# A change to a kernel

A Trainium2 kernel in raw Bass. Each change is traced through the code before it is run; then its result is given, and at the end why.

## The kernel

This version passes the check below. Parts that the changes do not touch are left out, as marked.

~~~python
import math
from contextlib import ExitStack
import concourse.bass as bass
from concourse import mybir
ALU = mybir.AluOpType
ACT = mybir.ActivationFunctionType
AX = mybir.AxisListType
F32 = mybir.dt.float32
F16 = mybir.dt.float16
I32 = mybir.dt.int32
U8 = mybir.dt.uint8
BF16 = mybir.dt.bfloat16
ds = bass.ds
P = 128
EPS = 1e-5
PAD_DST = 30000
FAR = 20000.0
NEVER = 4.0e6
def build(nc, x, src, dst, rel, w_rel_t, b_rel_col, b_rel_row, w_ih_t, b_ih_col, b_hh_col, w1_t, b1_col, w2_t, b2_col,
          w3_t, b3_row, wr_row, br_one, f1, f1_col, f2, f2_row, out):
    N, D = x.shape
    E = src.shape[0]
    H = f1.shape[1]
    KC = D // P
    HC = H // P
    NB = -(-N // P)
    SIZES = (4, 4, 4, 4, 4, 3, 2)
    NS = len(SIZES)
    LAST = N - (NB - 1) * P
    TE = -(-E // P)
    TC = -(-(TE + 4) // P)
    TW = TC * P
    RQ = 8
    NSEL = max(1, int(0.5 * N)) - 1
    W = 2 * D
    HOT = 6
    A = 2 * NB
    CENTER = NB * P // 2
    OR = 6
    RR = 4
    KR, MORE_KEYS = 9, 7
    KEYS_ON = KR + MORE_KEYS
    NK = 8
    WIDE = 10
    GRAIN = 32
    KEYS = WIDE * A
    SLOT_PRICE = 0.09
    BITS = 4
    CAND = 1 << BITS
    ROUNDS = 32 // BITS
    SHARE = 5
    SCALE = 64.0
    AB = 8
    GT = 2
    PASSES = -(-TE // GT)
# ... lines 56 to 58 left out
    def blocks(s):
        return SIZES[s]
    def start_of(s):
        return sum(SIZES[:s])
    def super_of(b):
        return max(s for s in range(NS) if start_of(s) <= b)
    def reach(n, far=4.0):
        if n >= N:
            return TE, TE
        p = math.sqrt(n / N)
        middle, dev = E * p / P, far * math.sqrt(E * p * (1 - p)) / P
        return max(0, math.floor(middle - dev)), min(TE, math.ceil(middle + dev))
    def first_tile(b):
        return reach(b * P)[0]
    def end_tile(b):
        return reach((b + 1) * P)[1]
    TH = 4 * round(end_tile(HOT - 1) / 4)
    COLD = first_tile(HOT)
    NQ = -(-(TE - COLD) // 4)
    FIRST_BURSTS, LATER_BURST = 14, 7
    PAUSES = [4 * i for i in range(1, FIRST_BURSTS + 1)]
# ... lines 80 to 84 left out
        def moved(n, sign):
            d = n * P / E
            return max(0.0, d + sign * 3.3 * math.sqrt(d * (1 - d) / E))
# ... lines 88 to 90 left out
        before = N * (high ** 2 - max(0.0, high - moved(-i, 1)) ** 2)
# ... lines 92 to 114 left out
    def slots_of(nodes):
        return max(b for _, b in nodes) - min(a for a, _ in nodes)
    def widened(made):
        spare = NK * P - sum(slots_of(nodes) for _, _, nodes in made)
        assert spare >= 0
        while spare:
            before = spare
            for _, _, nodes in made:
                a, b = nodes[-1]
                if spare and b - a < WIDE and b == max(z for _, z in nodes) and slots_of(nodes) < P:
                    nodes[-1] = (a, b + 1)
                    spare -= 1
            assert spare < before
        return made
# ... lines 129 to 143 left out
    WINS = riffled(widened(windows()))
    NWIN = len(WINS)
    SLOT0 = [sum(slots_of(nodes) for _, _, nodes in WINS[:j]) for j in range(NWIN)]
    TILES = []
    for j, (t, c, nodes) in enumerate(WINS):
        base = SLOT0[j] - min(a for a, _ in nodes)
        TILES += [(t + i, base + a, base + b) for i, (a, b) in enumerate(nodes)]
    OFFSET = {t + i: a for t, _, nodes in WINS for i, (a, _) in enumerate(nodes)}
    WIDTH = {t: hi - lo for t, lo, hi in TILES}
# ... lines 153 to 166 left out
    PARTS = [part for j in range(NWIN) for part in cut(j)]
    HALVES = [[(p, max(lo, x), min(hi, y)) for p, (lo, hi) in enumerate(PARTS) if x < hi and y > lo] for _, x, y in TILES]
    FIRST_IN = [min(n for n in range(TH) if any(o == p for o, _, _ in HALVES[n])) for p in range(len(PARTS))]
    LAST_IN = [max(n for n in range(TH) if any(o == p for o, _, _ in HALVES[n])) for p in range(len(PARTS))]
    DONE = [max(LAST_IN[:p + 1]) for p in range(len(PARTS))]
    assert FIRST_IN == sorted(FIRST_IN) and all(DONE[p - 4] < FIRST_IN[p] for p in range(4, len(PARTS)))
    TICKS = [n for n in range(TH) if n % 4 == 3 or n in DONE]
    def ticked(n):
        return min(i for i, o in enumerate(TICKS) if o >= n) + 1
    def bank_wait(p):
        n = FIRST_IN[p]
        return n - 1 if n % 2 == 0 and n and (p < 4 or DONE[p - 4] < n - 1) else n
    def last_part(k):
        return max(p for p in range(len(PARTS)) if PARTS[p][0] < (k + 1) * P)
    REACH = [reach(n) for n in range(N + 1)]
    def spans():
        made, t = [], COLD
        for s in range(NS):
            end = REACH[min(N, (start_of(s) + blocks(s)) * P)][1]
            while t < end:
                base = max(HOT * P, min(n for n in range(N) if t < REACH[n + 1][1]))
                z = max(z for z in range(t + 1, end + 1) if max(n for n in range(N) if z - 1 >= REACH[n][0]) < base + P)
                if 0 < end - z < 5:
                    z = t + (end - t + 1) // 2
                made.append((base, t, z))
                t = z
        return made
    GW = spans()
    NG = len(GW)
    def span_of(t):
        return max(w for w in range(NG) if t >= GW[w][1])
    def own(w):
        return (GW[w + 1][0] if w + 1 < NG else N) - GW[w][0]
    def first_super(w):
        return super_of(GW[w][0] // P)
    def last_super(w):
        return super_of(min(NB - 1, (GW[w][0] + P - 1) // P))
    def spans_in(s):
        return [w for w in range(NG) if first_super(w) <= s <= last_super(w)]
    assert all(0 < own(w) <= P for w in range(NG)) and GW[0][0] == HOT * P and GW[-1][0] + P >= N
    def lowest(t):
        if t < TH:
            return GRAIN * min(b for b in range(HOT * P // GRAIN) if t < reach((b + 1) * GRAIN)[1] or (b + 1) * GRAIN == HOT * P)
        return GW[span_of(t)][0] if t < TE else 0
    def highest_hot(t):
        return GRAIN * (max(b for b in range(HOT * P // GRAIN) if t >= reach(b * GRAIN)[0]) + 1)
    def highest(t):
        if t < COLD:
            return highest_hot(t)
        return GW[span_of(t)][0] + P if t < GW[-1][1] else 2 * PAD_DST
    def segments(f, n):
        made = []
        for t in range(n):
            if made and made[-1][2] == f(t):
                made[-1][1] = t + 1
            else:
                made.append([t, t + 1, f(t)])
        return made
    LOWS = segments(lowest, TW)
    HIGHS = segments(highest, TW)
    OFFSETS = segments(lambda t: OFFSET[t], TH)
    WIDTHS = segments(lambda t: WIDTH[t], TH)
    N_CONSTS = 14
    N_BOUNDS = len(LOWS) + len(HIGHS) + len(OFFSETS) + len(WIDTHS)
    NH = super_of(HOT - 1) + 1
    def nodes_in(s, k):
        first, end = start_of(s) * P, min(start_of(s) + blocks(s), HOT) * P
        runs = [(lowest(t), highest_hot(t)) for t, x, y in TILES if x < (k + 1) * P and y > k * P]
        runs += [(k * P, (k + 1) * P)] if k < HOT else []
        made = []
        for lo, hi in sorted((max(first, lo), min(end, hi)) for lo, hi in runs):
            if lo < hi and made and lo <= made[-1][1]:
                made[-1] = (made[-1][0], max(hi, made[-1][1]))
            elif lo < hi:
                made.append((lo, hi))
        return made
    CHOSEN = [(s, k, lo, hi) for s in range(NH) for k in range(NK) for lo, hi in nodes_in(s, k)]
    SHORT = min([4] + [k for s, k, _, _ in CHOSEN if s])
    assert start_of(1) * P <= 512 and HOT <= start_of(2)
    CHUNKS = sorted((q, w) for w, (_, t, z) in enumerate(GW) for q in range((t - COLD) // 4, (z - 1 - COLD) // 4 + 1))
    FIRST_OF = {w: min(c for c, (_, o) in enumerate(CHUNKS) if o == w) for w in range(NG)}
    LAST_OF = {w: max(c for c, (_, o) in enumerate(CHUNKS) if o == w) for w in range(NG)}
    assert all(FIRST_OF[w] < LAST_OF[w] for w in range(NG))
    DONE_WITH = [max(c for c, (o, _) in enumerate(CHUNKS) if o == q) for q in range(NQ)]
    def tiles_of(c):
        q, w = CHUNKS[c]
        return (max(0, GW[w][1] - COLD - 4 * q), min(4, GW[w][2] - COLD - 4 * q))
    def quad_tiles(q):
        return min(4, TE - COLD - 4 * q)
    def landed_at(q):
        return sum(16 * quad_tiles(k) for k in range(q % RQ, q + 1, RQ))
    TURNS = PASSES * (HOT + NG) + 1
    def general_of(step):
        kind, i = step
        if kind == "hot":
            return i * P, P, i * 6 // (HOT + NG)
        return GW[i][0], own(i), (HOT + i) * 6 // (HOT + NG)
    HOMES = AB + 4 + NK - SHORT
    def free_behind(w):
        if w < AB + 4:
            return None
        if w < HOMES:
            return ("aggT", 1)
        return ("aggT", last_super(w - HOMES))
    with ExitStack() as ctx:
        def sb(name, shape, dt=F32):
            return ctx.enter_context(nc.sbuf_tensor(name, shape, dt))
        def sem(name):
            return ctx.enter_context(nc.semaphore(name))
        table = nc.dram_tensor("message_table", [2 * NB * P, W], F16).ap()
        X = sb("X", [P, NB, D])
        late = sb("late", [P, NB * D + 6 * 512 + HC * 512])
        Y = late[:, 0:NB * D].rearrange("p (t d) -> p t d", d=D)
        G = late[:, NB * D:NB * D + 6 * 512].rearrange("p (g n) -> p g n", g=6)
        big = late[:, NB * D + 6 * 512:NB * D + (6 + HC) * 512]
        T = late[:, 0:A * D].bitcast(F16).rearrange("p (a w) -> p a w", a=A)
        def both(t):
            return T.rearrange("p (r t) w -> p r t w", r=2)[:, :, t, :]
        assert A * D <= NB * D + (6 + HC) * 512
        half_a = sb("half_a", [P, KC * 3 * D + KC * H])
        WI = half_a[:, 0:KC * 3 * D].rearrange("p (c n) -> p c n", c=KC)
# ... lines 288 to 295 left out
        def n2T(s):
            return aggT if s == NS - 1 else fT
        def hidden_of(s):
            n = blocks(s) * P
            return G.rearrange("p g n -> p (g n)")[:, 0:HC * n].rearrange("p (c n) -> p c n", c=HC) if s == NS - 1 else hT
        def counts(k):
            half = half_a if k % 2 == 0 else half_b
            return half[:, 0:P * A // 2].bitcast(F16).rearrange("p (n a) -> p n a", a=A)
# ... lines 304 to 306 left out
        slot_row = half_a[:, 2 * TW + TH:2 * TW + TH + NK * P]
# ... lines 308 to 312 left out
        def pv(n, v=prep):
            return v[:, n * TW:(n + 1) * TW]
        src_i, dst_i, rel_i = pv(0, raw_i), pv(1, raw_i), pv(2, raw_i)
        dst_f, row_f = pv(3), pv(4)
        tmin_b = pv(5)
# ... lines 318 to 327 left out
        keyT = lists[:, TW:TW + TH]
# ... lines 329 to 333 left out
        def key_slot(t):
            i = t % KEYS_ON
            return oh_key[:, i * 512:(i + 1) * 512] if i < KR else spare_keys[i - KR]
# ... lines 337 to 340 left out
        iota16 = sb("iota16", [P, 512], F16)
# ... lines 342 to 344 left out
        WR = sb("WR", [P, 2, KC, D])
        more_sums = sb("more_sums", [P, NK - SHORT, D])
        def slot_sums(k):
            if k < SHORT:
                return fT[:, :, :].rearrange("p c n -> p (c n)")[:, k * D:(k + 1) * D]
            return more_sums[:, k - SHORT, :]
# ... lines 351 to 354 left out
        def agg(w):
            return sums_of[w % HOMES]
        chosen, used = {}, [0, 0]
        for i, (s, k, lo, hi) in enumerate(CHOSEN):
            home = (oh_key, oh_row)[s]
            chosen[i] = home[:, used[s]:used[s] + 2 * (hi - lo)].bitcast(F32)
            used[s] += 2 * (hi - lo)
        assert used[0] <= KR * 512 and used[1] <= RR * 4 * P
        def feat(t):
            return agg_ring[:, t % AB, :]
        bias_row = onehot[:, 0:4 * D].bitcast(F32)
        iota = sb("iota", [P, P])
        W1 = sb("W1", [P, KC, P])
        W2 = sb("W2", [P, P])
        W3 = sb("W3", [P, D])
        br_col = sb("br_col", [P, 4])
        bi = sb("bi", [P, 6])
        bh = sb("bh", [P, 6])
        bg = sb("bg", [P, 6])
        b1 = sb("b1", [P, 1])
        b2 = sb("b2", [P, 1])
# ... lines 376 to 380 left out
        ident = sb("ident", [P, P])
        ones = sb("ones", [P, P])
        pcol = sb("pcol", [P, 1])
        ones16 = sb("ones16", [P, P], F16)
        zeros16 = sb("zeros16", [P, P], F16)
        earlier = sb("earlier", [P, P], F16)
        st = sb("st", [P, 4, 6])
        mv = sb("mv", [P, NB, 2])
        ve = sb("ve", [P, NB])
        sd = sb("sd", [P, NB])
        rs = sb("rs", [P, NB])
        wcol = sb("wcol", [P, NB])
        tmm = sb("tmm", [P, 2, TC])
        slot_node = sb("slot_node", [P, NK])
        slot_own = sb("slot_own", [P, NK])
        bad = sb("bad", [P, 1])
        away = sb("away", [P, 3])
        plan = sb("plan", [1, 1], I32)
        g_rows = sb("g_rows", [P, GT, W], F16)
        g_hot = sb("g_hot", [P, GT, P], F16)
        pause_out = sb("pause_out", [P, 12, 4])
        g_index = sb("g_index", [P, GT], I32)
        mw = sb("mw", [P, NB])
        digits = sb("digits", [P, CAND], I32)
        digits_f = sb("digits_f", [P, ROUNDS, CAND])
        base = sb("base", [P, CAND], I32)
        shifted = sb("shifted", [P, ROUNDS, CAND], I32)
        flip = sb("flip", [P, CAND], I32)
        cand = sb("cand", [P, CAND], I32)
        cand_f = cand[:, :].bitcast(F32)
        tally = sb("tally", [P, CAND])
        digit = sb("digit", [P, 1], I32)
        found = sb("found", [P, 1], I32)
        found_f = found[:, :].bitcast(F32)
        sign = sb("sign", [P, 2], I32)
        pad_low = sb("pad_low", [P, 1])
        above = sb("above", [P, NB])
        n_above = sb("n_above", [P, 1])
        room = sb("room", [P, 1])
        equal = sb("equal", [P, NB], F16)
        shifts = [sb(f"shifts{i}", [P, 32 + NB]) for i in range(2)]
        equal_before = sb("equal_before", [P, NB], F16)
        AG = [ctx.enter_context(nc.psum_tensor(f"AG{i}", [P, 512], F32)) for i in range(2)]
        BIG = [ctx.enter_context(nc.psum_tensor(f"BIG{i}", [P, 512], F32)) for i in range(4)]
        SM = [ctx.enter_context(nc.psum_tensor(f"SM{i}", [P, 512], F32)) for i in range(2)]
        x_in = [sem(f"x_in{i}") for i in range(NS)]
        first_in = [sem(f"first_in{i}") for i in range(SIZES[0])]
        rel_in = sem("rel_in")
        summed = sem("summed")
        lows_done = sem("lows_done")
        edges_in = sem("edges_in")
# ... lines 432 to 435 left out
        consts = sem("consts")
        bounds_set = sem("bounds_set")
        ident_ready = sem("ident_ready")
# ... lines 439 to 444 left out
        sm_full = sem("sm_full")
# ... lines 446 to 478 left out
        big_items, sm_items, at = [], [], {}
        L2_BANKS = [SM[0], SM[1], AG[0], AG[1]]
        L2_ITEMS = NB
        def note(kind, key):
            lst = big_items if kind == "big" else sm_items
            at[(kind,) + key] = len(lst)
            lst.append(key)
        def down_parts(s):
            cuts = (0, 2, 4, 6, HC) if s < NS - 2 else (0, 3, 6, HC)
            return [range(a, z) for a, z in zip(cuts, cuts[1:])]
        steps_of = []
        PIECES = 25
        def piece(i):
            return range(A * i // PIECES, A * (i + 1) // PIECES)
        def bundles():
            fixed = []
            def downs(s, *js):
                return [("down", (s, j, h)) for j in js if s >= 0 and j < blocks(s) for h in range(len(down_parts(s)))]
            def hidden(s, lo, hi):
                return [("F1", (s, c)) for c in range(lo, hi)]
            def quarters(s, j, *pieces):
                return [("down", (s, j, h)) for h in pieces if s >= 0]
# ... lines 501 to 521 left out
        POINTS = {}
# ... lines 523 to 540 left out
        def chosen_time(s):
            return sum(hi - lo for o, _, lo, hi in CHOSEN if o == s) * KC * 4 / 2400
# ... lines 543 to 549 left out
            def land(q):
                while len(landed) <= q:
                    k = len(landed)
                    begin = max(landed[-1] if landed else 120.5, waited[k - RQ] + 3.0 if k >= RQ else 0.0)
                    landed.append(begin + 1.25 * quad_tiles(k) + (3.0 if k in PAUSES else 0.0))
                return landed[q]
# ... lines 556 to 588 left out
            def do(kind, s):
                nonlocal now
                starts.append(now)
                steps_of.append((kind, s))
                now += took(kind, s)
                ends[(kind, s)] = now
# ... lines 595 to 608 left out
            def blocked():
                w = CHUNKS[c][1]
                return LAST_OF[w] == c and free_behind(w) is not None and free_behind(w) not in ends
# ... lines 612 to 634 left out
        def other_orders():
            place = {step: i for i, step in enumerate(steps_of)}
            vector, scalar = [], []
            def ahead(i, lead, after=None):
                at_time = starts[i] - lead
                if after is not None:
                    at_time = max(at_time, starts[place[after] + 1])
                return at_time
            def late(end, *needed):
                return max(end, min([end + 8.0] + [starts[place[step]] - 4.0 for step in needed if step]))
            for t in range(TH):
                wait_at = place[("tile", t - t % 2)]
                vector.append((ahead(wait_at, 8.0, ("tile", t - KEYS_ON) if t >= KEYS_ON else None), 1, ("key", t)))
                if t % 4 == 0:
                    q = t // 4
                    i = place[("tile", max(0, t - 1))]
                    free = ("tile", 4 * (q - RR) + 3) if q >= RR else None
                    vector.append((ahead(i, 6.0, free), 0, ("rows", q)))
            for n in range(len(CHUNKS)):
                i = place[("chunk", max(0, n - 1))]
                vector.append((ahead(i, 5.0, ("chunk", n - OR) if n >= OR else None), 2, ("mask", n)))
            for i, (kind, s) in enumerate(steps_of):
# ... lines 657 to 700 left out
            def turn(s):
                for c in range(KC):
                    note("big", ("featT", s, c))
# ... lines 704 to 741 left out
        def share(s):
            return 1 if s == NS - 1 else 2
        def pairs(s):
            return -(-blocks(s) // 2)
        def pair(s, q):
            return min(2, blocks(s) - 2 * q)
        LISTS_AT, SLOTS_AT = 1, 2
        BIASES = {2: (0, 1), 4: (2, 3), 5: (4, 5, 6)}
# ... lines 750 to 754 left out
        for n, key in enumerate(big_items):
# ... lines 756 to 758 left out
        def _(sp):
            def load_x(s):
                lo, hi = start_of(s), min(start_of(s) + blocks(s), NB - 1)
                if hi > lo:
                    sp.dma_start(X[:, lo:hi, :], x[lo * P:hi * P, :].rearrange("(t p) d -> p t d", p=P)).then_inc(x_in[s], 16)
                if start_of(s) + blocks(s) == NB:
                    sp.wait_ge(pads_set, 1)
                    sp.dma_start(X[0:LAST, NB - 1, :], x[(NB - 1) * P:N, :]).then_inc(x_in[s], 16)
            for t in range(blocks(0)):
                sp.dma_start(X[:, t, :], x[t * P:(t + 1) * P, :]).then_inc(first_in[t], 16)
            load_x(1)
            full = E // P
            wide = full // P
            sp.wait_ge(pads_set, 4)
            for a, t in ((src, src_i), (dst, dst_i), (rel, rel_i)):
                t3 = t.rearrange("p (c e) -> p c e", c=TC)
                sp.dma_start(t3[:, 0:wide, :], a[0:wide * P * P].rearrange("(c p e) -> p c e", p=P, e=P)).then_inc(edges_in, 16)
                if full > wide * P:
                    sp.dma_start(t3[0:full - wide * P, wide, :],
# ... lines 778 to 788 left out
            for t, a in loads:
                sp.dma_start(t, a).then_inc(weights_in, 16)
            for s in range(NS):
                n = blocks(s)
                for r in range(2):
                    k = 2 * s + r
                    sp.wait_ge(lows_done, at[("sm", "L2", s, n - 1)] + 1)
                    row = (r * NB + start_of(s)) * P
                    sp.dma_start(table[row:row + n * P, :].rearrange("(t p) w -> p t w", p=P),
                                 T[:, r * NB + start_of(s):r * NB + start_of(s) + n, :]).then_inc(stored[k % 2], 16)
            sp.wait_ge(sm_full, at[("sm", "dense", NK - 2)] + 1)
            sp.dma_start(WI, w_ih_t.rearrange("(c p) n -> p c n", p=P)).then_inc(late_in[0], 16)
            sp.wait_ge(sm_full, at[("sm", "dense", NK - 1)] + 1)
            sp.dma_start(F1, f1.rearrange("(c p) n -> p c n", p=P)).then_inc(late_in[1], 16)
            sp.dma_start(F2, f2.rearrange("(c p) n -> p c n", p=P)).then_inc(late_in[2], 16)
            for n in range(NB):
                sp.wait_ge(out_ready, n + 1)
                if n < NB - 1:
                    sp.dma_start(out[n * P:(n + 1) * P, :], X[:, n, :]).then_inc(out_done, 16)
                else:
                    sp.dma_start(out[n * P:N, :], X[0:LAST, n, :]).then_inc(out_done, 16)
            sp.wait_ge(out_done, 16 * NB)
        @block.gpsimd
        def _(pool):
            nc.gpsimd.memset(X[:, NB - 1, :], 0.0).then_inc(pads_set, 1)
            nc.gpsimd.memset(src_i, 0).then_inc(pads_set, 1)
            nc.gpsimd.memset(rel_i, 0).then_inc(pads_set, 1)
            nc.gpsimd.memset(dst_i, PAD_DST).then_inc(pads_set, 1)
            nc.gpsimd.iota(iota[:, :], pattern=[[1, P]], base=0, channel_multiplier=0,
                           allow_small_or_imprecise_dtypes=True).then_inc(consts, 1)
            nc.gpsimd.iota(pcol[:, :], pattern=[[1, 1]], base=0, channel_multiplier=1,
                           allow_small_or_imprecise_dtypes=True).then_inc(consts, 1)
            nc.gpsimd.memset(ones[:, :], 1.0).then_inc(consts, 1)
            nc.gpsimd.iota(iota16[:, :], pattern=[[1, 512]], base=0, channel_multiplier=0,
                           allow_small_or_imprecise_dtypes=True).then_inc(consts, 1)
            for k in range(2):
                nc.gpsimd.iota(iota_b[:, k, :], pattern=[[1, P], [0, 4]], base=k * P - CENTER, channel_multiplier=0,
                               allow_small_or_imprecise_dtypes=True).then_inc(consts, 1)
            nc.gpsimd.iota(digits[:, :], pattern=[[1, CAND]], base=0, channel_multiplier=0).then_inc(consts, 1)
            nc.gpsimd.memset(flip[:, 0:CAND // 2], -1).then_inc(consts, 1)
            nc.gpsimd.memset(flip[:, CAND // 2:CAND], -2 ** 31).then_inc(consts, 1)
            for k in range(2):
                nc.gpsimd.memset(shifts[k][:, 0:32], 0.0).then_inc(consts, 1)
            nc.gpsimd.memset(ones16[:, :], 1.0).then_inc(consts, 1)
            nc.gpsimd.memset(zeros16[:, :], 0.0).then_inc(consts, 1)
            nc.gpsimd.iota(slot_own[:, :], pattern=[[P, NK]], base=0, channel_multiplier=1,
                           allow_small_or_imprecise_dtypes=True).then_inc(consts, 1)
            for t, made in ((low_t, LOWS), (high_t, HIGHS), (width_t, WIDTHS), (tile_low, OFFSETS)):
                for lo, hi, v in made:
                    nc.gpsimd.memset(t[:, lo:hi], float(v)).then_inc(bounds_set, 1)
            pool.wait_ge(plan_ready, 1)
            more = pool.value_load(plan[0:1, 0:1], min_val=0, max_val=PASSES)
# ... lines 841 to 882 left out
        def _(act):
            for t, a in ((WR[:, :, :, :], w_rel_t.rearrange("r (c p) n -> p r c n", p=P)), (br_col[:, :], b_rel_col),
                         (bias_row, b_rel_row.broadcast_to([P, 2 * D]))):
                act.dma_start(t, a).then_inc(rel_in, 16)
            def big(*key):
                n = at[("big",) + key]
                act.wait_ge(big_full, full_at[("big",) + key])
                return BIG[n % 4]
            def roots(n, lo, hi):
                act.wait_ge(var_ready, n)
                nc.scalar.activation(sd[:, lo:hi], ve[:, lo:hi], ACT.Sqrt).then_inc(std_ready, 1)
            def turn(s):
                for c in range(KC):
                    b = big("featT", s, c)
                    n = blocks(s) * P
                    nc.scalar.activation(fT[:, c, 0:n], b[:, 0:n], ACT.Copy).then_inc(big_free, 1)
# ... lines 899 to 903 left out
            for s in range(NS):
# ... lines 905 to 932 left out
                if s == SLOTS_AT:
                    b = big("slots")
                    nc.scalar.activation(slot_node[:, :], b[:, 0:NK], ACT.Copy).then_inc(big_free, 1)
            def evict(p):
                lo, hi = PARTS[p]
                for r in (lo // P, (hi - 1) // P):
                    if r >= 2 and (lo <= r * P < hi):
                        act.wait_ge(sm_full, at[("sm", "dense", r - 2)] + 1)
                act.wait_ge(counted, ticked(DONE[p]))
                b = BIG[at[("big", "window", p)] % 4]
                mid = min(hi, (lo // P + 1) * P)
# ... lines 944 to 989 left out
        def _(pe):
            def big(*key):
                n = at[("big",) + key]
                if n >= 4:
                    pe.wait_ge(big_free, n - 3)
                return BIG[n % 4]
            def sm(*key):
                n = at[("sm",) + key]
                if n < L2_ITEMS:
                    if n >= 4:
                        pe.wait_ge(summed, n - 3)
                    return L2_BANKS[n % 4]
                if n >= L2_ITEMS + 2:
                    pe.wait_ge(sm_free, n - L2_ITEMS - 1)
                return SM[n % 2]
            def read(*key):
                pe.wait_ge(big_free, at[("big",) + key] + 1)
            def turn(name, s, tile):
                for c in range(KC):
                    b = big(name, s, c)
                    for j in range(blocks(s)):
                        last = nc.tensor.transpose(b[:, j * P:(j + 1) * P], tile(j)[:, c * P:(c + 1) * P], ident[:, :])
                    last.then_inc(big_full, 1)
            def feat_turn(s):
                if s == 0:
                    pe.wait_ge(ident_ready, 1)
                pe.wait_ge(feat_ready, s + 1)
                turn("featT", s, lambda j: feat(start_of(s) + j))
# ... lines 1018 to 1063 left out
            def linear(bank, n, weight, data, depth):
                for k in range(depth):
                    last = nc.tensor.matmul(bank[:, 0:n], weight(k), data(k), start=(k == 0), stop=(k == depth - 1))
                last.then_inc(big_full, 1)
            def phase(kind, s):
# ... lines 1069 to 1102 left out
                elif kind == "W3":
                    read("W2", s)
                    for q in range(pairs(s)):
                        b = sm("W3", s, q)
                        for j in range(pair(s, q)):
                            t = 2 * q + j
                            last = nc.tensor.matmul(b[:, j * D:(j + 1) * D], aggT[:, 1, t * P:(t + 1) * P], W3[:, :],
                                                    start=True, stop=True)
                        last.then_inc(sm_full, 1)
                elif kind == "n2T":
                    pe.wait_ge(n2_ready, s + 1)
                    turn("n2T", s, lambda j: n2[:, j, :])
            def hidden(s, c):
                if s == 0 and c == 0:
                    pe.wait_ge(late_in[1], 16)
                if c == 0:
                    read("n2T", s, KC - 1)
                n = blocks(s) * P
                linear(big("F1", s, c), n, lambda k: F1[:, k, c * P:(c + 1) * P], lambda k: n2T(s)[:, k, 0:n], KC)
            def down(s, j, h):
# ... lines 1123 to 1133 left out
                if h == len(down_parts(s)) - 1 and (j % k == k - 1 or j == blocks(s) - 1):
                    last.then_inc(sm_full, 1)
            def pick(r):
                pe.wait_ge(cand_ready, r + 1)
                w = SHARE * CAND
                for i in range(NB // SHARE):
                    last = nc.tensor.matmul(AG[1][:, 0:w], ones16[:, :], at_least[:, i * w:(i + 1) * w],
                                            start=(i == 0), stop=(i == NB // SHARE - 1))
                last.then_inc(cand_counted, 1)
            def ties():
                pe.wait_ge(cand_ready, ROUNDS + 1)
                nc.tensor.matmul(AG[1][:, 0:1], ones[:, :], n_above[:, :], start=True, stop=True)
                nc.tensor.matmul(AG[1][:, 64:64 + NB], earlier[:, :], equal[:, :], start=True, stop=False)
                nc.tensor.matmul(AG[1][:, 64:64 + NB], ones16[:, :], equal_before[:, :], start=False,
                                 stop=True).then_inc(cand_counted, 1)
            pe.wait_ge(lows_done, L2_ITEMS)
            pe.wait_ge(weights_in, 16 * N_LOADS)
# ... lines 1151 to 1173 left out
            def count(n):
# ... lines 1175 to 1182 left out
                if due:
                    pe.wait_ge(big_free, at[("big", "window", due[-1])] - 3)
                rows = oh_row[:, (n // 4 % RR) * 4 * P:(n // 4 % RR + 1) * 4 * P].rearrange("p (n t) -> p n t", t=4)
                for p, lo, hi in HALVES[n]:
# ... lines 1187 to 1190 left out
                if n in TICKS:
                    mm.then_inc(counted, 1)
            def dense(k, i):
                if i == 0:
                    read("window", last_part(k))
                    sm("dense", k)
                bank = SM[at[("sm", "dense", k)] % 2]
                for a in piece(i):
                    mm = nc.tensor.matmul(bank[:, :], counts(k)[:, :, a], T[:, a, :], start=(a == 0), stop=(a == A - 1),
                                          skip_group_check=True)
                if i == PIECES - 1:
                    mm.then_inc(sm_full, 1)
            def visit(c):
                q, w = CHUNKS[c]
# ... lines 1205 to 1240 left out
        def _(dve):
            steps = [0]
            def step(ins):
                steps[0] += 1
                ins.then_inc(v_step, 1)
                dve.wait_ge(v_step, steps[0])
            def sm(*key):
                n = at[("sm",) + key]
                dve.wait_ge(sm_full, n + 1)
                return SM[n % 2]
            dve.wait_ge(consts, 2)
            nc.vector.tensor_scalar(ident[:, :], iota[:, :], pcol[:, :], None, ALU.is_equal).then_inc(ident_ready, 1)
            def constants():
                dve.wait_ge(consts, N_CONSTS)
                nc.vector.tensor_scalar(earlier[:, :], iota[:, :], pcol[:, :], None, ALU.is_gt)
                for r in range(ROUNDS):
                    last = nc.vector.tensor_scalar(shifted[:, r, :], digits[:, :], 32 - BITS - BITS * r, None, ALU.logical_shift_left)
                step(last)
                nc.vector.tensor_copy(digits_f[:, 0, :], digits[:, :])
                nc.vector.tensor_copy(digits_f[:, 1:ROUNDS, :], shifted[:, 1:ROUNDS, :])
                step(nc.vector.tensor_tensor(cand[:, :], shifted[:, 0, :], flip[:, :], ALU.bitwise_xor))
                nc.vector.memset(cand[:, 0:1], 0)
                nc.vector.tensor_scalar(pad_low[:, :], pcol[:, :], float(LAST), -3e38, ALU.is_ge, ALU.mult)
            def ln(s):
# ... lines 1265 to 1281 left out
            def edge_lists():
# ... lines 1283 to 1288 left out
                dve.wait_ge(lists_ready, 1)
                dve.wait_ge(consts, N_CONSTS)
                for m in range(2):
                    for c in range(TC):
# ... lines 1293 to 1295 left out
            def add_bias(i):
                dve.wait_ge(sm_full, i + 1)
                nc.vector.tensor_tensor(sums[:, i % 4, :], L2_BANKS[i % 4][:, :], bias_row, ALU.add).then_inc(summed, 1)
            def low(i):
                dve.wait_ge(hi_ready, i + 1)
                t = both(i)
                nc.vector.scalar_tensor_tensor(t[:, :, D:W], sums[:, i % 4, :].rearrange("p (r d) -> p r d", r=2), 0.0,
                                               t[:, :, 0:D], ALU.max, ALU.subtract).then_inc(lows_done, 1)
            def lows(s):
                i, n = start_of(s), blocks(s)
                for j in range(n):
                    add_bias(i + j)
                    if j:
                        low(i + j - 1)
                low(i + n - 1)
            def make_windows():
                dve.wait_ge(bounds_set, N_BOUNDS)
                dve.wait_ge(big_free, at[("big", "spread", 3)] + 1)
                for j, (t, c, nodes) in enumerate(WINS):
                    first, k, m = min(a for a, _ in nodes), slots_of(nodes), len(nodes)
                    nc.vector.tensor_scalar(slot_row[:, SLOT0[j]:SLOT0[j] + k], iota[:, 0:k], tmin_b[:, c:c + 1], float(first),
                                            ALU.add, ALU.add)
                    last = nc.vector.tensor_scalar(tile_low[:, t:t + m], tile_low[:, t:t + m], tmin_b[:, c:c + 1], None, ALU.add)
                step(last)
                dve.sem_inc(slots_ready, 1)
                far = tmp[:, 0:TH]
                nc.vector.tensor_tensor(low_t[:, 0:TH], low_t[:, 0:TH], tile_low, ALU.max)
                step(nc.vector.scalar_tensor_tensor(far, tmax_b[:, 0:TH], float(HOT * P - 1), tile_low, ALU.min, ALU.subtract))
                nc.vector.tensor_tensor(far, far, width_t, ALU.is_ge)
                nc.vector.tensor_tensor(tmin_b, tmin_b, low_t, ALU.is_lt)
# ... lines 1326 to 1346 left out
            def biases(*supers):
                if supers[0] == 0:
                    dve.wait_ge(weights_in, 16 * N_LOADS)
                    nc.vector.tensor_tensor(bg[:, :], bi[:, :], bh[:, :], ALU.add).then_inc(bias_ready, 1)
                for s in supers:
                    t, n = start_of(s), blocks(s)
                    nc.vector.tensor_tensor(X[:, t:t + n, :], X[:, t:t + n, :],
                                            b3[:, :].unsqueeze(1).broadcast_to([P, n, D]), ALU.add)
# ... lines 1355 to 1371 left out
            def residual(s):
                for q in range(pairs(s)):
                    b = sm("W3", s, q)
                    k, a = pair(s, q), start_of(s) + 2 * q
                    step(nc.vector.tensor_tensor(X[:, a:a + k, :], X[:, a:a + k, :],
                                                 b[:, 0:k * D].rearrange("p (t d) -> p t d", d=D), ALU.add))
                    dve.sem_inc(sm_free, 1)
# ... lines 1379 to 1393 left out
            def weigh(s):
# ... lines 1395 to 1397 left out
                for j in range(nb):
                    nc.vector.tensor_tensor_reduce(out=junk[:, j * D:(j + 1) * D], in0=n2[:, j, :], in1=wr[:, :], scale=1.0,
                                                   scalar=0.0, op0=ALU.mult, op1=ALU.add,
                                                   accum_out=wcol[:, t0 + j:t0 + j + 1]).then_inc(v_step, 1)
                steps[0] += nb
                dve.wait_ge(v_step, steps[0])
# ... lines 1404 to 1408 left out
            def gates(s):
                n = blocks(s) * P
                dve.wait_ge(big_free, at[("big", "gate", s, 3)] + 1)
                nc.vector.tensor_tensor(G[:, 0:2, 0:n], G[:, 0:2, 0:n], G[:, 2:4, 0:n], ALU.mult).then_inc(c_ready, 1)
                dve.wait_ge(tc_ready, s + 1)
                dve.wait_ge(big_free, at[("big", "gate", s, 5)] + 1)
                nc.vector.tensor_tensor(hnT[:, :, 0:n], G[:, 4:6, 0:n], G[:, 2:4, 0:n], ALU.mult).then_inc(hn_ready, 1)
            def add(s, q):
                b = sm("F2", s, q)
                a = start_of(s) + share(s) * q
                k = min(share(s), start_of(s) + blocks(s) - a)
                nc.vector.tensor_tensor(Y[:, a:a + k, :], b[:, 0:k * D].rearrange("p (t d) -> p t d", d=D),
                                        fb2[:, :].unsqueeze(1).broadcast_to([P, k, D]), ALU.add).then_inc(sm_free, 1)
            def mark_candidates():
                nc.vector.tensor_tensor(at_least.rearrange("p (t k) -> p t k", k=CAND),
                                        wcol[:, :].unsqueeze(2).broadcast_to([P, NB, CAND]),
                                        cand_f.unsqueeze(1).broadcast_to([P, NB, CAND]), ALU.is_ge).then_inc(cand_ready, 1)
            def pick(r):
                dve.wait_ge(cand_counted, r + 1)
# ... lines 1428 to 1449 left out
            def ties():
# ... lines 1451 to 1453 left out
                for i, d in enumerate((1, 2, 4, 8, 16)):
                    a, z = shifts[i % 2], shifts[(i + 1) % 2]
                    step(nc.vector.tensor_tensor(z[:, 32:32 + NB], a[:, 32:32 + NB], a[:, 32 - d:32 - d + NB], ALU.add))
                nc.vector.tensor_copy(equal_before[:, :], shifts[1][:, 31:31 + NB]).then_inc(cand_ready, 1)
                add(NS - 2, 0)
                dve.wait_ge(cand_counted, ROUNDS + 1)
# ... lines 1460 to 1467 left out
            def general(point):
                first, n, _ = general_of(point)
                with dve.If(more > 0):
                    dve.reg_mov(column, 0)
                    with dve.Fori(0, more):
                        dve.wait_ge(g_used, dve.snap(turn_at, min_val=1, max_val=TURNS))
                        dve.sem_inc(g_seen, 1)
                        target = dstT[:, ds(dve.snap(column, min_val=0, max_val=TW - GT), GT)]
                        if n < P:
                            nc.vector.memset(g_hot[:, :, n:P], 0.0)
                        for i in range(GT):
                            last = nc.vector.tensor_scalar(g_hot[:, i, 0:n], iota[:, 0:n], target[:, i:i + 1], float(-first),
                                                           ALU.subtract, ALU.is_equal)
                        last.then_inc(g_masks, 1)
                        dve.reg_add(turn_at, turn_at, 1)
                        dve.reg_add(column, column, GT)
            def key(n):
                t, lo, hi = TILES[n]
                if n == 0:
                    dve.wait_ge(lows_done, NB)
                if n >= KEYS_ON:
                    dve.wait_ge(counted, ticked(n - KEYS_ON))
                made = nc.vector.tensor_scalar(key_slot(n)[:, 0:(hi - lo) * A], iota16[:, 0:(hi - lo) * A], keyT[:, t:t + 1],
                                               None, ALU.is_equal)
                if n % 2 or n == TH - 1:
                    made.then_inc(keys_made, 1)
            def rows(q):
                if q >= RR:
                    dve.wait_ge(counted, ticked(4 * (q - RR) + 3))
                t, to = TILES[4 * q][0], (q % RR) * 4 * P
                nc.vector.tensor_tensor(oh_row[:, to:to + 4 * P].rearrange("p (n t) -> p n t", t=4),
                                        row16[:, t:t + 4].unsqueeze(1).broadcast_to([P, P, 4]),
                                        iota16[:, 0:4 * P].rearrange("p (n t) -> p n t", t=4), ALU.is_equal).then_inc(rows_made, 1)
            def dense_sum(k):
                bank = sm("dense", k)
                step(nc.vector.tensor_copy(slot_sums(k), bank[:, 0:D]))
                nc.vector.tensor_tensor(slot_sums(k), bank[:, D:W], slot_sums(k), ALU.add).then_inc(sm_free, 1)
            def choose():
                dve.wait_ge(counted, ticked(TH - 1))
                step(nc.vector.tensor_tensor(slot_node[:, :], slot_node[:, :], slot_own[:, :], ALU.subtract))
                step(nc.vector.scalar_tensor_tensor(slot_node[:, :], slot_node[:, :], away[:, 2:3], slot_own[:, :], ALU.mult,
                                                    ALU.add))
                for i, (s, k, lo, hi) in enumerate(CHOSEN):
                    first = start_of(s) * P
                    last = nc.vector.tensor_scalar(chosen[i], iota16[:, lo - first:hi - first], slot_node[:, k:k + 1],
                                                   float(-first), ALU.subtract, ALU.is_equal)
                last.then_inc(chosen_ready, 1)
            moved = [0]
            def mask(c):
                q, w = CHUNKS[c]
                lo, hi = tiles_of(c)
                if c == FIRST_OF[w]:
                    if w >= 2:
                        dve.wait_ge(oh_ready, LAST_OF[w - 2] + 1)
                    nc.vector.tensor_scalar(iota_b[:, w % 2, :], iota_b[:, w % 2, :],
                                            float(GW[w][0] - (GW[w - 2][0] if w >= 2 else w * P)), None, ALU.add).then_inc(nodes_ready, 1)
                    moved[0] += 1
                    dve.wait_ge(nodes_ready, moved[0])
# ... lines 1526 to 1528 left out
                nc.vector.tensor_tensor(onehot[:, (c % OR) * 4 * P:(c % OR + 1) * 4 * P].rearrange("p (n t) -> p n t", t=4)[:, :, lo:hi],
                                        dst16[:, t + lo:t + hi].unsqueeze(1).broadcast_to([P, P, hi - lo]),
                                        iota_b[:, w % 2, :].rearrange("p (n t) -> p n t", t=4)[:, :, lo:hi],
                                        ALU.is_equal).then_inc(oh_ready, 1)
            def close(w):
                dve.wait_ge(visited, LAST_OF[w] + 1)
                if free_behind(w) is not None:
                    dve.wait_ge(big_full, full_at[("big",) + free_behind(w) + (KC - 1,)])
                nc.vector.tensor_reduce(agg(w), AG[w % 2][:, :].rearrange("p (h d) -> p d h", h=2), AX.X,
                                        ALU.add).then_inc(agg_done, 1)
# ... lines 1539 to 1568 left out
            for t in range(NB):
                if t + 1 in last_adds:
                    add(*last_adds[t + 1])
                if t in last_adds:
                    dve.wait_ge(sm_free, at[("sm", "F2") + last_adds[t]] + 1 - L2_ITEMS)
                nc.vector.scalar_tensor_tensor(X[:, t, :], Y[:, t, :], mw[:, t:t + 1], X[:, t, :], ALU.mult,
                                               ALU.add).then_inc(out_ready, 1)
N_LOADS = 12
N_REL_LOADS = 3
N_EDGE_LOADS = 9
def kernel(**inputs):
# ... lines 1580 to 1583 left out
    D = a["x"].shape[1]
    def gates(w):
        return np.concatenate([w[0:D], w[2 * D:3 * D], w[3 * D:4 * D]])
    def cols(v):
        return v.reshape(-1, P).T
# ... lines 1589 to 1603 left out
    for name, v in laid.items():
        v = np.ascontiguousarray(v)
        arrays[f"in_{name}"] = v
        args.append(nc.dram_tensor(f"in_{name}", v.shape, mybir.dt.from_np(v.dtype), kind="ExternalInput").ap())
    args.append(nc.dram_tensor("out", a["x"].shape, F32, kind="ExternalOutput").ap())
# ... lines 1609 to 1612 left out
~~~

## The check

Each version is built for the chip and then run in the instruction-level simulator with its race detector on. The run must end, and the outputs must be finite and agree with the reference within bounds. A version can fail by a data race, a semaphore race, a deadlock, NaN or inf, wrong values, a read of memory that it has not written, or a refusal by the build. The simulator fills memory that was never written with NaN and refuses most reads of bytes that still belong to an earlier tile.

## Change 1, to the kernel above

~~~diff
--- before.py
+++ after.py
@@ -33,14 +33,14 @@
     RQ = 8
     NSEL = max(1, int(0.5 * N)) - 1
     W = 2 * D
-    HOT = 6
+    HOT = 7
     A = 2 * NB
     CENTER = NB * P // 2
     OR = 6
     RR = 4
-    KR, MORE_KEYS = 9, 7
+    KR, MORE_KEYS = 8, 7
     KEYS_ON = KR + MORE_KEYS
-    NK = 8
+    NK = 9
     WIDE = 10
     GRAIN = 32
     KEYS = WIDE * A
@@ -226,7 +226,7 @@
     HIGHS = segments(highest, TW)
     OFFSETS = segments(lambda t: OFFSET[t], TH)
     WIDTHS = segments(lambda t: WIDTH[t], TH)
-    N_CONSTS = 14
+    N_CONSTS = 13
     N_BOUNDS = len(LOWS) + len(HIGHS) + len(OFFSETS) + len(WIDTHS)
     NH = super_of(HOT - 1) + 1
     def nodes_in(s, k):
@@ -363,7 +363,6 @@
         def feat(t):
             return agg_ring[:, t % AB, :]
         bias_row = onehot[:, 0:4 * D].bitcast(F32)
-        iota = sb("iota", [P, P])
         W1 = sb("W1", [P, KC, P])
         W2 = sb("W2", [P, P])
         W3 = sb("W3", [P, D])
@@ -389,7 +388,7 @@
         ve = sb("ve", [P, NB])
         sd = sb("sd", [P, NB])
         rs = sb("rs", [P, NB])
-        wcol = sb("wcol", [P, NB])
+        wcol, mw, above = [keyT[:, i * NB:(i + 1) * NB] for i in range(3)]
         tmm = sb("tmm", [P, 2, TC])
         slot_node = sb("slot_node", [P, NK])
         slot_own = sb("slot_own", [P, NK])
@@ -400,7 +399,6 @@
         g_hot = sb("g_hot", [P, GT, P], F16)
         pause_out = sb("pause_out", [P, 12, 4])
         g_index = sb("g_index", [P, GT], I32)
-        mw = sb("mw", [P, NB])
         digits = sb("digits", [P, CAND], I32)
         digits_f = sb("digits_f", [P, ROUNDS, CAND])
         base = sb("base", [P, CAND], I32)
@@ -408,18 +406,17 @@
         flip = sb("flip", [P, CAND], I32)
         cand = sb("cand", [P, CAND], I32)
         cand_f = cand[:, :].bitcast(F32)
-        tally = sb("tally", [P, CAND])
+        tally = keyT[:, 3 * NB:3 * NB + CAND]
         digit = sb("digit", [P, 1], I32)
         found = sb("found", [P, 1], I32)
         found_f = found[:, :].bitcast(F32)
         sign = sb("sign", [P, 2], I32)
         pad_low = sb("pad_low", [P, 1])
-        above = sb("above", [P, NB])
         n_above = sb("n_above", [P, 1])
         room = sb("room", [P, 1])
-        equal = sb("equal", [P, NB], F16)
+        equal = keyT[:, 4 * NB:5 * NB].bitcast(F16)[:, 0:NB]
         shifts = [sb(f"shifts{i}", [P, 32 + NB]) for i in range(2)]
-        equal_before = sb("equal_before", [P, NB], F16)
+        equal_before = keyT[:, 5 * NB:6 * NB].bitcast(F16)[:, 0:NB]
         AG = [ctx.enter_context(nc.psum_tensor(f"AG{i}", [P, 512], F32)) for i in range(2)]
         BIG = [ctx.enter_context(nc.psum_tensor(f"BIG{i}", [P, 512], F32)) for i in range(4)]
         SM = [ctx.enter_context(nc.psum_tensor(f"SM{i}", [P, 512], F32)) for i in range(2)]
@@ -814,13 +811,11 @@
             nc.gpsimd.memset(src_i, 0).then_inc(pads_set, 1)
             nc.gpsimd.memset(rel_i, 0).then_inc(pads_set, 1)
             nc.gpsimd.memset(dst_i, PAD_DST).then_inc(pads_set, 1)
-            nc.gpsimd.iota(iota[:, :], pattern=[[1, P]], base=0, channel_multiplier=0,
+            nc.gpsimd.iota(iota16[:, :], pattern=[[1, 512]], base=0, channel_multiplier=0,
                            allow_small_or_imprecise_dtypes=True).then_inc(consts, 1)
             nc.gpsimd.iota(pcol[:, :], pattern=[[1, 1]], base=0, channel_multiplier=1,
                            allow_small_or_imprecise_dtypes=True).then_inc(consts, 1)
             nc.gpsimd.memset(ones[:, :], 1.0).then_inc(consts, 1)
-            nc.gpsimd.iota(iota16[:, :], pattern=[[1, 512]], base=0, channel_multiplier=0,
-                           allow_small_or_imprecise_dtypes=True).then_inc(consts, 1)
             for k in range(2):
                 nc.gpsimd.iota(iota_b[:, k, :], pattern=[[1, P], [0, 4]], base=k * P - CENTER, channel_multiplier=0,
                                allow_small_or_imprecise_dtypes=True).then_inc(consts, 1)
@@ -1249,10 +1244,10 @@
                 dve.wait_ge(sm_full, n + 1)
                 return SM[n % 2]
             dve.wait_ge(consts, 2)
-            nc.vector.tensor_scalar(ident[:, :], iota[:, :], pcol[:, :], None, ALU.is_equal).then_inc(ident_ready, 1)
+            nc.vector.tensor_scalar(ident[:, :], iota16[:, 0:P], pcol[:, :], None, ALU.is_equal).then_inc(ident_ready, 1)
             def constants():
                 dve.wait_ge(consts, N_CONSTS)
-                nc.vector.tensor_scalar(earlier[:, :], iota[:, :], pcol[:, :], None, ALU.is_gt)
+                nc.vector.tensor_scalar(earlier[:, :], iota16[:, 0:P], pcol[:, :], None, ALU.is_gt)
                 for r in range(ROUNDS):
                     last = nc.vector.tensor_scalar(shifted[:, r, :], digits[:, :], 32 - BITS - BITS * r, None, ALU.logical_shift_left)
                 step(last)
@@ -1313,7 +1308,7 @@
                 dve.wait_ge(big_free, at[("big", "spread", 3)] + 1)
                 for j, (t, c, nodes) in enumerate(WINS):
                     first, k, m = min(a for a, _ in nodes), slots_of(nodes), len(nodes)
-                    nc.vector.tensor_scalar(slot_row[:, SLOT0[j]:SLOT0[j] + k], iota[:, 0:k], tmin_b[:, c:c + 1], float(first),
+                    nc.vector.tensor_scalar(slot_row[:, SLOT0[j]:SLOT0[j] + k], iota16[:, 0:k], tmin_b[:, c:c + 1], float(first),
                                             ALU.add, ALU.add)
                     last = nc.vector.tensor_scalar(tile_low[:, t:t + m], tile_low[:, t:t + m], tmin_b[:, c:c + 1], None, ALU.add)
                 step(last)
@@ -1476,7 +1471,7 @@
                         if n < P:
                             nc.vector.memset(g_hot[:, :, n:P], 0.0)
                         for i in range(GT):
-                            last = nc.vector.tensor_scalar(g_hot[:, i, 0:n], iota[:, 0:n], target[:, i:i + 1], float(-first),
+                            last = nc.vector.tensor_scalar(g_hot[:, i, 0:n], iota16[:, 0:n], target[:, i:i + 1], float(-first),
                                                            ALU.subtract, ALU.is_equal)
                         last.then_inc(g_masks, 1)
                         dve.reg_add(turn_at, turn_at, 1)
~~~

### Trace

1. Inventory, in diff order.
- `HOT` goes 6 to 7, `KR` 9 to 8, `NK` 8 to 9. These reach TH, COLD, the windows, the key ring, the slots, `counts(k)`, `dense(k)`, `more_sums`, `slot_row` and the late loads.
- `N_CONSTS` goes 14 to 13.
- The F32 tensor `iota` goes.
- `wcol`, `mw`, `above`, `tally`, `equal` and `equal_before` become views of `keyT`.
- GpSimd writes `iota16` first, in place of `iota`. The second `iota16` write goes.
- Vector reads `iota16` in `ident`, `earlier`, `make_windows` and `general`.

2. Count of `consts`. The increments are now iota16 1, pcol 2, ones 3, two iota_b 5, digits 6, two flip halves 8, two shifts 10, ones16 11, zeros16 12, slot_own 13. That equals 13. The early `dve.wait_ge(consts, 2)` must cover iota16 and pcol. Those are the first two instructions that increment `consts`, both on the Pool queue. Could ones (third) supply a count before pcol or iota16 is finished? Completion needs all eight cores of an instruction, and each core takes its instructions in order, so ones cannot be complete on all cores before the two ahead of it. The wait holds.

3. Values in `iota16`. It holds 0..511 in F16, and integers up to 2048 are exact there. `ident` compares 0..127 with pcol. In `make_windows` the output is F32 `slot_row`, and Vector computes in FP32, so adding `tmin_b` and `first` loses nothing through the F16 input. In `general` the subtraction is also FP32 inside the engine, before the F16 mask is written. These operands are legal mixed-dtype SBUF inputs.

4. The `keyT` views. `sum(SIZES)` is 4*5+3+2 = 25 = NB. The views take columns 0:25, 25:50, 50:75, tally 75:91, equal in 100:125 and equal_before in 125:150. They do not overlap one another, since 3*NB+CAND = 91 < 100. They need TH >= 150; E is not printed, so that total cannot be formed here. An F32 slice of 25 columns bitcast to F16 has 50, of which 25 are taken.
Could a key read come after a `weigh` write? `key(n)` reads `keyT[:, t:t + 1]` on Vector, and `choose` waits `counted` for `ticked(TH - 1)`. The PE counts need every key, and `weigh` works on node results that need the dense sums. So the last key read is finished before `wcol` is written. Other aliases of `lists` are in left-out lines.

5. PSUM and key ring. `KEYS_ON` becomes 15. `key(n)` waits `ticked(n - KEYS_ON)` and `key_slot` uses `t % KEYS_ON` with `i < KR`, so both follow the constant. Slot 14 is `spare_keys[6]`, still inside seven spares. The asserts on `used` depend on windows that cannot be formed from the printed lines: home 0 holds 4096 F16 elements, home 1 holds 2048. `HOT <= start_of(2)` reads 7 <= 8.

6. Space. `more_sums` grows by 1 KiB per partition or somewhat more if SHORT moves. `iota` frees 512 bytes, a removed key slot frees 1 KiB, if `oh_key` is sized by KR, and the small tensors free some more. The growth is small.

7. Parity of the nine dense groups. `counts(k)` is:
`half = half_a if k % 2 == 0 else half_b`.
With NK = 8 the groups were 0..7. Group 6 was the last in `half_a` and group 7 the last in `half_b`. With NK = 9 the groups are 0..8, so group 7 is in `half_b` and group 8 is in `half_a` again.
Who else writes `half_a`? `WI = half_a[:, 0:KC * 3 * D]` is loaded by the SP queue:
`sp.wait_ge(sm_full, at[("sm", "dense", NK - 2)] + 1)` then `sp.dma_start(WI, ...)`.
Before the change the wait was for dense(6), the last reader of `half_a`. Now it is for dense(7), a reader of `half_b`.

8. Do the bytes overlap? `dense_sum` splits a 512-column bank at D and W = 2D, so D = 256 and KC = 2. WI covers columns 0:1536 of `half_a`. A = 50, so `counts(8)` covers P*A/2 = 3200 columns, 0:3200. WI lies wholly inside it.

9. Is group 8 really populated? `widened` runs `while spare:` until the slots sum to NK*P = 1152, so slots 1024..1151 exist. `dense(8, i)` reads `counts(k)[:, :, a]` for all 50 values of a over 25 pieces, and only its last piece increments `sm_full`.

10. Is there any order between the WI load and that use? First group: `dense(0)` reads half_a, and `evict` for r = 2 waits for dense(0) before refilling it. Middle: r = 6 waits for dense(4). Last: r = 8 waits for `at[("sm", "dense", 6)] + 1`. So ScalarE may fill `counts(8)` from dense(6) on.
Dense(7) finishes and increments `sm_full`; the SP wait opens and the DMA begins writing 0:1536. Nothing makes it wait for dense(8). The PE waits in dense(8) are `read("window", last_part(k))` and the sm bank wait; neither names `late_in[0]`, and they could not order the DMA behind the reads in any case. The evictions into `counts(8)` are likewise unordered with the DMA, or are ordered only as earlier writes.
Could an earlier wait on SP cover it? The waits before it are on `pads_set` and on `lows_done` for the table stores, which precede the counting keys (`key(0)` waits `lows_done` NB). None covers dense(8). The later wait for `NK - 1` stands after the WI `dma_start`, so it guards only F1 and F2.
The Trainium skill's DMA page says the order an author has comes from semaphores: the issuer waits before it issues. Here that wait names the wrong group, so the DMA write and the PE reads of `half_a` conflict.

11. Remaining places. `slot_row` grows to 1152 columns at `2 * TW + TH`; its neighbours are in left-out lines. `slots` copies `b[:, 0:NK]` into a `[P, NK]` tensor, which fits. Odd NK leaves `at[("sm", "dense", k)] % 2` consistent, as it reads the item list.

12. Weighing. The WI load over `counts(8)` is unordered on every schedule, and the race detector should meet it before outputs are compared. If it slipped by, dense sums of group 8 would be wrong. A build refusal through an unseen assert or alias stays possible. The forecast is a data race between the WI DMA and the use of `counts(8)` in `half_a`.

Verdict before the run: it fails with a data race (chance of passing: 5 in 100).

### Result

The version produced NaN or inf.

~~~text
NonfiniteError: half_a has 246 nan elements, 1.50146484375%
~~~

## Trying a fix

Step 10 found this fault. The message's `half_a` operand has 246 / 0.0150146 = 16384 elements, one [128, 128] slice of `counts(8)`: F16 words, likely float32 halves of WI. The load needs a wait for dense(8), the last reader of `half_a`; F1 and F2 already have it.

~~~diff
--- before.py
+++ after.py
@@ -794,5 +794,5 @@
                     sp.dma_start(table[row:row + n * P, :].rearrange("(t p) w -> p t w", p=P),
                                  T[:, r * NB + start_of(s):r * NB + start_of(s) + n, :]).then_inc(stored[k % 2], 16)
-            sp.wait_ge(sm_full, at[("sm", "dense", NK - 2)] + 1)
+            sp.wait_ge(sm_full, at[("sm", "dense", NK - 1)] + 1)
             sp.dma_start(WI, w_ih_t.rearrange("(c p) n -> p c n", p=P)).then_inc(late_in[0], 16)
             sp.wait_ge(sm_full, at[("sm", "dense", NK - 1)] + 1)
~~~

The WI load now starts after the last matmul of dense(8), so `counts(8)` keeps its F16 words until they are read, and its evictions are over too. New risk: a gate phase that the left-out order puts before dense(8) would wait for WI and deadlock. The new `keyT` views, the larger `slot_row` or an unprinted place tied to NK may hide a second fault. A pass is more likely than not. Chance of passing: 76 in 100.

The patched version passed the check.

The run confirms that the moved wait ends the non-finite read, though the patched version was not run on a chip. It cures the fault: with NK = 9, `NK - 1` is 8, the last even group, so no more order is added than needed, and only the overlap of the `WI` load with dense(8) goes. With an even NK the line would wait one group too long. The feared deadlock did not occur.

## Why change 1 failed

`counts(k)` alternates by the parity of k, so a load into `half_a` has to wait for the last even group. In the kernel before the change NK = 8 made `NK - 2` equal 6, which was that group; the expression held only while NK was even.

The rule comes from the code; the DMA page adds that between dependent DMAs the order an author has is the completion semaphore, on which the issuer waits before it issues. A chip would be harmed too: the load can overwrite counts still to be read.

The trace in hindsight. Steps 7 to 10 reached the cause, and their numbers hold. The false step is 12: "the race detector should meet it before outputs are compared". It set the race only against the comparison of outputs, and its fallback was merely that "dense sums of group 8 would be wrong". It did not consider that overwritten counts could be NaN.

What the matmul reads was never worked out. The printed `.bitcast(F16)` on F32 `half_a`, the even stride A = 50 and the F32 `WI` load show that matmuls with an even `a` take low halves of F32 words, of which about one in 32 is NaN if the bits are near random. The check also names NaN or inf as a failure, and the message names `half_a`, an operand, rather than an output, so a non-finite operand can end the run before a race report. The count agrees: `WI` covers 3072 F16 words, so for one `a` it covers 61 or 62 of the 128 columns of the operand, and one in 32 of those elements is about 244 to 248, against the 246 reported.

To carry over. When a buffer alternates by parity and the group count changes by one, recompute which group last uses each half for every wait written from the count, such as `NK - 2`. If F32 data can land under an F16 view, a NaN at the first read is a possible report as well as a race.
